# Semaphore waits with a zero target across the expert loops: primed store counters, skipped waits and a moved split wait

A Trainium2 kernel in raw Bass, reviewed for correctness before it was run.

## The reference

~~~python
import numpy as np
import jax
import jax.numpy as jnp
def _softmax(x, axis=-1):
    return jax.nn.softmax(x, axis=axis)
def _gelu(x):
    return jax.nn.gelu(x, approximate=True)
def _silu(x):
    return jax.nn.silu(x)
def _sigmoid(x):
    return jax.nn.sigmoid(x)
def _layernorm(x, axis=-1, eps=1e-05):
    m = jnp.mean(x, axis=axis, keepdims=True)
    v = jnp.var(x, axis=axis, keepdims=True)
    return (x - m) / jnp.sqrt(v + eps)
def _scatter_add(tgt, idx, src, axis=0):
    return tgt.at[idx].add(src)
def _segment_sum(src, seg, n):
    return jax.ops.segment_sum(src, seg, n)
kernel_name = 'mk_macaron_d1_jaxref_r4_72dc9d'
def setup_inputs(seed: int=0):
    np.random.seed(seed)
    _w = jnp.asarray
    def _L0_attn_setup():
        import jax, jax.numpy as jnp
        import numpy as np
        D_MODEL, D_K, D_V, N_HEADS = (256, 64, 64, 16)
        B, T = (4, 512)
        def _xavier(key, shape, gain):
            fan_in, fan_out = (shape[0], shape[1])
            a = gain * np.sqrt(6.0 / (fan_in + fan_out))
            return jax.random.uniform(key, shape, jnp.float32, -a, a)
        key = jax.random.key(seed)
        ks = jax.random.split(key, 6)
        H, dk, dv, d = (N_HEADS, D_K, D_V, D_MODEL)
        return {'x': jax.random.normal(ks[0], (B, T, d), jnp.float32), 'W_q': _xavier(ks[1], (d, H * dk), 0.1), 'W_k': _xavier(ks[2], (d, H * dk), 0.1), 'W_v': _xavier(ks[3], (d, H * dv), 0.1), 'W_gate': _xavier(ks[4], (d, H * dk), 0.01), 'b_gate': jnp.full((H * dk,), 3.0, jnp.float32), 'W_o': _xavier(ks[5], (H * dv, d), 0.1)}
    _L0_attn_in = _L0_attn_setup()
    def _L0_ffn_setup():
        import jax, jax.numpy as jnp
        import numpy as np
        B, T, C = (8, 512, 256)
        H = 1024
        E = 8
        K = 2
        LOAD_FACTOR = 1.2
        N_LAYER = 12
        def _get_expert_inputs(x, logits, expert_capacity):
            Tt = logits.shape[0]
            Cc = x.shape[1]
            top_k_logits, expert_indices = jax.lax.top_k(logits, K)
            expert_probs = jax.nn.softmax(top_k_logits, axis=-1)
            ei = jnp.swapaxes(expert_indices, 0, 1).ravel()
            one_hot = jax.nn.one_hot(ei, E, dtype=jnp.int32)
            pos = jnp.cumsum(one_hot, axis=0) * one_hot - 1
            pos = pos.reshape(-1, Tt, E)
            pos = jnp.swapaxes(pos, 0, 1)
            pos = jnp.max(pos, axis=2)
            ei = jnp.swapaxes(ei.reshape(-1, Tt), 0, 1)
            buf = jnp.zeros((E, expert_capacity, Cc), x.dtype)
            xr = jnp.repeat(x, K, axis=0)
            expert_inputs = buf.at[ei.ravel(), pos.ravel()].add(xr)
            return (expert_probs, pos, ei, expert_inputs)
        key = jax.random.key(seed)
        ks = jax.random.split(key, 9)
        std = 0.02
        proj_std = 0.02 * (2 * N_LAYER) ** (-0.5)
        return {'x': jax.random.normal(ks[0], (B, T, C), jnp.float32), 'router_w': jax.random.normal(ks[1], (C, E), jnp.float32) * std, 'router_b': jnp.zeros((E,), jnp.float32), 'w_c_fc': jax.random.normal(ks[2], (E, C, H), jnp.float32) * std, 'b_c_fc': jnp.zeros((E, 1, H), jnp.float32), 'w_gate': jax.random.normal(ks[3], (E, C, H), jnp.float32) * std, 'b_gate': jnp.zeros((E, 1, H), jnp.float32), 'w_c_proj': jax.random.normal(ks[4], (E, H, C), jnp.float32) * proj_std, 'b_c_proj': jnp.zeros((E, 1, C), jnp.float32)}
    _L0_ffn_in = _L0_ffn_setup()
    _d = {'L0_attn_x': _L0_attn_in['x'], 'L0_attn_W_q': _L0_attn_in['W_q'], 'L0_attn_W_k': _L0_attn_in['W_k'], 'L0_attn_W_v': _L0_attn_in['W_v'], 'L0_attn_W_gate': _L0_attn_in['W_gate'], 'L0_attn_b_gate': _L0_attn_in['b_gate'], 'L0_attn_W_o': _L0_attn_in['W_o'], 'L0_ffn_router_w': _L0_ffn_in['router_w'], 'L0_ffn_router_b': _L0_ffn_in['router_b'], 'L0_ffn_w_c_fc': _L0_ffn_in['w_c_fc'], 'L0_ffn_b_c_fc': _L0_ffn_in['b_c_fc'], 'L0_ffn_w_gate': _L0_ffn_in['w_gate'], 'L0_ffn_b_gate': _L0_ffn_in['b_gate'], 'L0_ffn_w_c_proj': _L0_ffn_in['w_c_proj'], 'L0_ffn_b_c_proj': _L0_ffn_in['b_c_proj']}
    _x0 = _d['L0_attn_x']
    _d['L0_attn_x'] = jax.random.normal(jax.random.fold_in(jax.random.key(seed), 1), (1, 4096, 256), dtype=_x0.dtype)
    del _x0
    return _d
def reference(L0_attn_x, L0_attn_W_q, L0_attn_W_k, L0_attn_W_v, L0_attn_W_gate, L0_attn_b_gate, L0_attn_W_o, L0_ffn_router_w, L0_ffn_router_b, L0_ffn_w_c_fc, L0_ffn_b_c_fc, L0_ffn_w_gate, L0_ffn_b_gate, L0_ffn_w_c_proj, L0_ffn_b_c_proj):
    def _L0_attn_ref(x, W_q, W_k, W_v, W_gate, b_gate, W_o):
        import jax, jax.numpy as jnp
        import numpy as np
        D_MODEL, D_K, D_V, N_HEADS = (256, 64, 64, 16)
        B, T = (4, 512)
        def _xavier(key, shape, gain):
            fan_in, fan_out = (shape[0], shape[1])
            a = gain * np.sqrt(6.0 / (fan_in + fan_out))
            return jax.random.uniform(key, shape, jnp.float32, -a, a)
        Bn, Tn, d = x.shape
        H, dk, dv = (N_HEADS, D_K, D_V)
        q = (x @ W_q).reshape(Bn, Tn, H, dk)
        k = (x @ W_k).reshape(Bn, Tn, H, dk)
        v = (x @ W_v).reshape(Bn, Tn, H, dv)
        a = jax.nn.sigmoid(x @ W_gate + b_gate).reshape(Bn, Tn, H, dk)
        def step(S, qkva):
            q_t, k_t, v_t, a_t = qkva
            S = a_t[..., None] * S + k_t[..., None] * v_t[..., None, :]
            o_t = jnp.einsum('bhk,bhkv->bhv', q_t, S)
            return (S, o_t)
        S0 = jnp.zeros((Bn, H, dk, dv), x.dtype)
        qs = jnp.moveaxis(q, 1, 0)
        ks_ = jnp.moveaxis(k, 1, 0)
        vs = jnp.moveaxis(v, 1, 0)
        as_ = jnp.moveaxis(a, 1, 0)
        _, outs = jax.lax.scan(step, S0, (qs, ks_, vs, as_))
        out = jnp.moveaxis(outs, 0, 1).reshape(Bn, Tn, H * dv)
        return out @ W_o
    def _L0_ffn_ref(x, router_w, router_b, w_c_fc, b_c_fc, w_gate, b_gate, w_c_proj, b_c_proj):
        import jax, jax.numpy as jnp
        import numpy as np
        B, T, C = (8, 512, 256)
        H = 1024
        E = 8
        K = 2
        LOAD_FACTOR = 1.2
        N_LAYER = 12
        def _get_expert_inputs(x, logits, expert_capacity):
            Tt = logits.shape[0]
            Cc = x.shape[1]
            top_k_logits, expert_indices = jax.lax.top_k(logits, K)
            expert_probs = jax.nn.softmax(top_k_logits, axis=-1)
            ei = jnp.swapaxes(expert_indices, 0, 1).ravel()
            one_hot = jax.nn.one_hot(ei, E, dtype=jnp.int32)
            pos = jnp.cumsum(one_hot, axis=0) * one_hot - 1
            pos = pos.reshape(-1, Tt, E)
            pos = jnp.swapaxes(pos, 0, 1)
            pos = jnp.max(pos, axis=2)
            ei = jnp.swapaxes(ei.reshape(-1, Tt), 0, 1)
            buf = jnp.zeros((E, expert_capacity, Cc), x.dtype)
            xr = jnp.repeat(x, K, axis=0)
            expert_inputs = buf.at[ei.ravel(), pos.ravel()].add(xr)
            return (expert_probs, pos, ei, expert_inputs)
        Bb, Tt, Cc = x.shape
        logits = jnp.einsum('btc,ce->bte', x, router_w) + router_b
        cap = int(LOAD_FACTOR * K * Tt // E)
        probs, pos, idx, einp = jax.vmap(lambda xb, lb: _get_expert_inputs(xb, lb, cap))(x, logits)
        if Bb % E == 0:
            t = einp.reshape(E, Bb // E, E, cap, Cc)
            t = jnp.swapaxes(t, 0, 2)
        else:
            t = jnp.swapaxes(einp, 0, 1)
        einp2 = t.reshape(E, Bb * cap, Cc)
        h = jnp.einsum('eti,eih->eth', einp2, w_c_fc) + b_c_fc
        g = jnp.einsum('eti,eih->eth', einp2, w_gate) + b_gate
        o = jnp.einsum('eth,eho->eto', jax.nn.silu(h * g), w_c_proj) + b_c_proj
        if Bb % E == 0:
            o = o.reshape(E, Bb // E, E, cap, Cc)
            o = jnp.swapaxes(o, 0, 2)
            o = o.reshape(Bb, E, cap, Cc)
        else:
            o = o.reshape(E, Bb, cap, Cc)
            o = jnp.swapaxes(o, 0, 1)
        def collect(eo, i, p, pr):
            sel = eo[i, p]
            return jnp.sum(pr[..., None] * sel, axis=1)
        return jax.vmap(collect)(o, idx, pos, probs)
    x = L0_attn_x
    x = x + 0.5 * _L0_ffn_ref(_layernorm(x, axis=-1), L0_ffn_router_w, L0_ffn_router_b, L0_ffn_w_c_fc, L0_ffn_b_c_fc, L0_ffn_w_gate, L0_ffn_b_gate, L0_ffn_w_c_proj, L0_ffn_b_c_proj)
    x = x + _L0_attn_ref(_layernorm(x, axis=-1), L0_attn_W_q, L0_attn_W_k, L0_attn_W_v, L0_attn_W_gate, L0_attn_b_gate, L0_attn_W_o)
    x = x + 0.5 * _L0_ffn_ref(_layernorm(x, axis=-1), L0_ffn_router_w, L0_ffn_router_b, L0_ffn_w_c_fc, L0_ffn_b_c_fc, L0_ffn_w_gate, L0_ffn_b_gate, L0_ffn_w_c_proj, L0_ffn_b_c_proj)
    return x
_drawn_inputs = setup_inputs
def setup_inputs(seed=0):
    import zlib
    import numpy as np
    out = dict(_drawn_inputs(seed))
    spreads = {'L0_attn_b_gate': (3.0, 0.6),
     'L0_ffn_router_b': (0.0, 0.1),
     'L0_ffn_b_c_fc': (0.0, 0.8),
     'L0_ffn_b_gate': (0.0, 0.8),
     'L0_ffn_b_c_proj': (0.0, 0.1)}
    factors = {'L0_attn_W_q': 8.0,
     'L0_attn_W_k': 8.0,
     'L0_attn_W_v': 8.0,
     'L0_attn_W_gate': 64.0,
     'L0_attn_W_o': 8.0,
     'L0_ffn_w_c_fc': 8.0,
     'L0_ffn_w_gate': 8.0,
     'L0_ffn_w_c_proj': 8.0}
    for name, (base, spread) in spreads.items():
        noise = np.random.default_rng([zlib.crc32(name.encode()), seed]).standard_normal(out[name].shape)
        drawn = base * np.exp(spread * noise) if base else spread * noise
        out[name] = jnp.asarray(drawn.astype(out[name].dtype))
    for name, factor in factors.items():
        out[name] = (out[name] * factor).astype(out[name].dtype)
    return out
~~~

## The kernel before

This version passed the check below.

Parts that the change does not touch are left out, as marked.

~~~python
from contextlib import ExitStack
import concourse.bass as bass
from concourse import mybir
ALU = mybir.AluOpType
ACT = mybir.ActivationFunctionType
AX_X = mybir.AxisListType.X
F32 = mybir.dt.float32
F32R = mybir.dt.float32r
BF16 = mybir.dt.bfloat16
U32 = mybir.dt.uint32
P = 128
T = 4096
C = 256
KC = C // P
TILES = T // P
EPS = 1e-5
E = 8
TOPK = 2
HID = 1024
HJ = HID // P
CAP = int(1.2 * TOPK * T // E)
ROWS = E * CAP
PICKS = TOPK * TILES
SKIP = 1 << 17
BIG = 1e30
GROUPS = [(s, min(512, CAP - s)) for s in range(0, CAP, 512)]
GROUP_TILES = [[(o, min(P, n - o)) for o in range(0, n, P)] for _, n in GROUPS]
Y_TILES = sum(len(t) for t in GROUP_TILES)
NG = len(GROUPS)
UNITS = NG * HJ
HEADS = 16
DH = 64
NPAIR = HEADS * DH // P
SUPER = 4
NSUP = TILES // SUPER
QUARTERS = 4
QT = TILES // QUARTERS
SW = SUPER * P
HALF = P // 2
LIMIT = 80.0
BLOCKS = [(0, q * QT, QT) for q in range(QUARTERS)] + [(1, 0, TILES)]
CLEAR_ROWS = 8
CLEAR = CLEAR_ROWS * P
CLEARS = -(-ROWS // CLEAR)
CONSTS = 5
ATT_CLEARS = 8
RING = 16
assert ROWS % CLEAR_ROWS == 0 and NG == 3 and Y_TILES % 2 == 0
class Steps:
    def __init__(self, eng, sem):
        self.eng, self.sem, self.base, self.n = eng, sem, 0, 0
    def after(self, ins):
        ins.then_inc(self.sem, 1)
        self.n += 1
        self.eng.wait_ge(self.sem, self.base + self.n)
    def loop(self, lo, hi, per, body):
        start = self.base + self.n
        with self.eng.Fori(lo, hi) as i:
            self.base, self.n = start + (i - lo) * per, 0
            body(i)
            assert self.n == per, (self.n, per)
        self.base, self.n = start + (hi - lo) * per, 0
def macaron(nc, x_in, w_q, w_k, w_v, w_gate, b_gate, w_o, router_w, router_b,
            w_fc, b_fc, w_g, b_g, w_proj, b_proj, out):
    with ExitStack() as ctx:
        def sb(name, shape, dt=F32):
            return ctx.enter_context(nc.sbuf_tensor(name, shape, dt))
        def sem(name):
            return ctx.enter_context(nc.semaphore(name))
        expert_in = nc.dram_tensor("expert_in", (ROWS, C), F32, kind="Internal").ap()
        expert_out = nc.dram_tensor("expert_out", (ROWS, C), F32, kind="Internal").ap()
# ... lines 72 to 156 left out
        bank = [ctx.enter_context(nc.psum_tensor(f"bank{i}", [P, 512], F32)) for i in range(8)]
# ... lines 158 to 177 left out
        slots_made = sem("slots_made")
        scattered = [sem(f"scattered{i}") for i in range(4)]
        fc_staged = sem("fc_staged")
        proj_staged = sem("proj_staged")
        fc_hi_made, fc_split = sem("fc_hi_made"), sem("fc_split")
        proj_hi_made, proj_split = sem("proj_hi_made"), sem("proj_split")
        bias_loaded = sem("bias_loaded")
        xg_loaded = [sem("xg_loaded0"), sem("xg_loaded1")]
        xg_turned = sem("xg_turned")
        xt_hi_made, xt_split = sem("xt_hi_made"), sem("xt_split")
        up_done = sem("up_done")
        g_copied = sem("g_copied")
        hg_made = sem("hg_made")
        silu_made = sem("silu_made")
        s_hi_made, s_split = sem("s_hi_made"), sem("s_split")
        y_done = sem("y_done")
        y_copied = sem("y_copied")
        y_stored = [sem("y_stored0"), sem("y_stored1")]
        rows_got = [sem(f"rows_got{i}") for i in range(RING)]
        row1_added, combined = sem("row1_added"), sem("combined")
        aw_staged = [sem(f"aw_staged{i}") for i in range(5)]
        aw_hi_made, aw_split = sem("aw_hi_made"), sem("aw_split")
        stats4_made, var4_made = sem("stats4_made"), sem("var4_made")
        log_var4_made, rstd4_made = sem("log_var4_made"), sem("rstd4_made")
        att_cleared = sem("att_cleared")
        xna_made, xna_turned = sem("xna_made"), sem("xna_turned")
        xa_hi_made, xa_split = sem("xa_hi_made"), sem("xa_split")
        z_done, q_done, k_done = sem("z_done"), sem("q_done"), sem("k_done")
        z_used, log_made, log_summed = sem("z_used"), sem("log_made"), sem("log_summed")
        near_made, far_made, qk_made = sem("near_made"), sem("far_made"), sem("qk_made")
        v_done, v_copied = sem("v_done"), sem("v_copied")
        k_turned, kdt_copied = sem("k_turned"), sem("kdt_copied")
        scores_done, prob_made = sem("scores_done"), sem("prob_made")
        kv_done, state_ready, state_kept = sem("kv_done"), sem("state_ready"), sem("state_kept")
        o_done, ot_hi_made, ot_split = sem("o_done"), sem("ot_hi_made"), sem("ot_split")
        wo_done, wo_added = sem("wo_done"), sem("wo_added")
        stored = sem("stored")
        block = ctx.enter_context(nc.Block())
        def as_f32(ap):
            return ap.bitcast(F32)
        def has_last_group(eng, e):
            return eng.value_load(long[0:1, bass.ds(e, 1)], min_val=0, max_val=1)
        def passes(hi_lo_a, hi_lo_b):
            (ah, al), (bh, bl) = hi_lo_a, hi_lo_b
            return [(ah, bh), (ah, bl), (al, bh)]
        tok = "(i p) c -> p i c"
        @block.sync
        def _(sp):
            sp.dma_start(router[:], router_w.rearrange("(a p) e -> p a e", p=P)).then_inc(small_loaded, 16)
            sp.dma_start(router_bias[:], router_b.rearrange("(a e) -> a e", a=1).to_broadcast([P, E])).then_inc(small_loaded, 16)
            sp.dma_start(rows[0:E * HJ, 0:P], b_fc.rearrange("e a (j p) -> (e a j) p", p=P)).then_inc(small_loaded, 16)
            sp.dma_start(rows[0:E * HJ, P:2 * P], b_g.rearrange("e a (j p) -> (e a j) p", p=P)).then_inc(small_loaded, 16)
            sp.dma_start(rows[0:NPAIR, 2 * P:3 * P], b_gate.rearrange("(j p) -> j p", p=P)).then_inc(small_loaded, 16)
            for i in range(4):
                n = TILES // 4
                sp.dma_start(x[:, i * n:(i + 1) * n, :],
                             x_in[0, i * n * P:(i + 1) * n * P, :].rearrange(tok, p=P)).then_inc(x_loaded[i], 16)
            sp.wait_ge(zero_made, 1)
            for at in range(0, ROWS, CLEAR):
                n = min(CLEAR, ROWS - at) // CLEAR_ROWS
                sp.dma_start(expert_in[at:at + n * CLEAR_ROWS, :].rearrange("(p a) c -> p (a c)", a=CLEAR_ROWS),
                             as_f32(halves[0:n, 0:CLEAR_ROWS * C])).then_inc(cleared, 16)
            def load_rows(r, e, n):
                u = r * E + e
                sp.wait_ge(xg_turned, [u * NG, u * NG, u * NG + 1][n])
                buf = n % 2
                s, m = GROUPS[n]
                full = m // P
                at = e * CAP + s
                sp.dma_start(xg[buf][:, 0:full, :],
                             expert_in[bass.ds(at, full * P), :].rearrange(tok, p=P)).then_inc(xg_loaded[buf], 16)
                if m % P:
                    sp.dma_start(xg[buf][0:m % P, full, :],
                                 expert_in[bass.ds(at + full * P, m % P), :]).then_inc(xg_loaded[buf], 16)
            def stage_fc(r, e):
                sp.wait_ge(fc_split, (r * E + e) * 8)
                sp.dma_start(raw_fc, w_fc[e].rearrange("(a p) n -> p a n", p=P)).then_inc(fc_staged, 16)
                sp.dma_start(raw_g, w_g[e].rearrange("(a p) n -> p a n", p=P)).then_inc(fc_staged, 16)
            def stage_proj(r, e):
                sp.wait_ge(proj_split, (r * E + e) * 4)
                sp.dma_start(raw_proj, w_proj[e].rearrange("(a p) n -> p a n", p=P)).then_inc(proj_staged, 16)
            def load_bias(r, e):
                sp.dma_start(y_bias, b_proj[e].to_broadcast([P, C])).then_inc(bias_loaded, 16)
            def store_y(r, e, t):
                u = r * E + e
                sp.wait_ge(y_copied, u * Y_TILES + t + 1)
                n = t // 4 if t < 8 else 2
                o, m = GROUP_TILES[n][t - 4 * n]
                at = e * CAP + GROUPS[n][0] + o
                sp.dma_start(expert_out[bass.ds(at, m), :], y_sb[0:m, t % 2, :]).then_inc(y_stored[t % 2], 16)
            def stage_attention(n, *producer):
                w = (w_q, w_k, w_gate, w_v, w_o)[n]
                sp.wait_ge(*producer)
                sp.dma_start(raw_w[n].rearrange("p (a n) -> p a n", a=w.shape[0] // P),
                             w.rearrange("(a p) n -> p a n", p=P)).then_inc(aw_staged[n], 16)
            def expert(r, e, last):
                load_rows(r, e, 2)
                if not last:
                    stage_fc(r, e + 1)
                    stage_proj(r, e + 1)
                elif r == 0:
                    stage_attention(0, fc_split, E * 8)
                    stage_attention(1, fc_split, E * 8)
                    stage_attention(2, proj_split, E * 4)
                    stage_attention(3, xg_turned, E * NG)
                for t in range(4):
                    store_y(r, e, t)
                if not last:
                    load_rows(r, e + 1, 0)
                    load_rows(r, e + 1, 1)
                elif r == 0:
                    stage_attention(4, s_split, E * UNITS)
                for t in range(4, Y_TILES):
                    store_y(r, e, t)
                if not last:
                    load_bias(r, e + 1)
            for r in range(2):
                quarter = (r + 1) * TOPK * QT * 16
# ... lines 296 to 300 left out
                sp.wait_ge(scattered[3], quarter)
                load_rows(r, 0, 0)
                load_rows(r, 0, 1)
                load_bias(r, 0)
                with sp.Fori(0, E - 1) as e:
                    expert(r, e, False)
                expert(r, E - 1, True)
            with sp.Fori(0, TILES) as i:
                sp.wait_ge(combined, TILES + i + 1)
                sp.dma_start(out[0, bass.ds(i * P, P), :], x[:, bass.ds(i, 1), :].rearrange("p a c -> p (a c)")).then_inc(stored, 16)
            sp.wait_ge(stored, TILES * 16)
        @block.gpsimd
        def _(pool):
            steps = Steps(pool, pool_steps)
            steps.after(nc.gpsimd.memset(ident[:], 0.0))
            steps.after(nc.gpsimd.memset(causal[:], 1.0))
            steps.after(nc.gpsimd.memset(before[:], 1.0))
            nc.gpsimd.affine_select(out=ident[:], in_=ident[:], compare_op=ALU.not_equal, fill=1.0, base=0,
                                    pattern=[[-1, P]], channel_multiplier=1).then_inc(consts_made, 1)
            nc.gpsimd.affine_select(out=causal[:], in_=causal[:], compare_op=ALU.is_ge, fill=0.0, base=0,
                                    pattern=[[1, P]], channel_multiplier=-1).then_inc(consts_made, 1)
            nc.gpsimd.affine_select(out=before[:], in_=before[:], compare_op=ALU.is_gt, fill=0.0, base=0,
                                    pattern=[[1, P]], channel_multiplier=-1).then_inc(consts_made, 1)
            nc.gpsimd.memset(limit[:], LIMIT).then_inc(consts_made, 1)
            nc.gpsimd.iota(rank[:], [[-1, E]], base=E, channel_multiplier=0,
                           allow_small_or_imprecise_dtypes=True).then_inc(consts_made, 1)
            for r in range(2):
                for n, (k, first, tiles) in enumerate(BLOCKS):
                    pool.wait_ge(slots_made, r * len(BLOCKS) + n + 1)
                    if r == 0 and n == 0:
                        pool.wait_ge(cleared, CLEARS * 16)
                    for i in range(first, first + tiles):
                        j = k * TILES + i
                        pool.indirect_dma_start(expert_in,
                                                bass.IndirectOffsetOnAxis(ap=write_slot[:, j:j + 1], axis=0),
                                                xn[:, i, :], None, bounds_check=ROWS - 1,
                                                oob_is_err=False).then_inc(scattered[i // QT], 16)
                for b in range(2):
                    pool.wait_ge(y_stored[b], (r + 1) * E * Y_TILES // 2 * 16)
                ring, buffers = (SUPER, got4) if r == 0 else (RING, got)
                for i in range(TILES):
                    if i >= ring:
                        pool.wait_ge(combined, r * TILES + i - ring + 1)
                    for k in range(TOPK):
                        j = k * TILES + i
                        pool.indirect_dma_start(buffers[:, i % ring, k, :], None, expert_out,
                                                bass.IndirectOffsetOnAxis(ap=read_slot[:, j:j + 1], axis=0)
                                                ).then_inc(rows_got[i % ring], 16)
        @block.tensor
        def _(pe):
            pe.wait_ge(consts_made, CONSTS)
            pe.wait_ge(small_loaded, 16 * 5)
            for n, (k, at) in enumerate(((E * HJ, 0), (E * HJ, P), (NPAIR, 2 * P))):
                pe.transpose(bank[n][:, 0:k], rows[0:k, at:at + P], ident[0:k, 0:k]).then_inc(bias_turned, 1)
            def route(r):
                def turn_xn(s):
                    pe.wait_ge(xn_made, (r * NSUP + s + 1) * SUPER)
                    for kc in range(KC):
                        for b in range(SUPER):
                            m = pe.transpose(bank[6 * (s % 2) + kc][:, b * P:(b + 1) * P],
                                             xn[:, s * SUPER + b, kc * P:(kc + 1) * P], ident[:])
                    m.then_inc(xn_turned, 1)
                def count(n):
                    k, first, tiles = BLOCKS[n]
                    cols = slice((k * TILES + first) * E, (k * TILES + first + tiles) * E)
                    pe.wait_ge(hot_made[k], r * QUARTERS + (QUARTERS if k else n + 1))
                    if n:
                        pe.wait_ge(slots_made, r * len(BLOCKS) + n)
                    pe.matmul(bank[3][:, cols], before[:], hot[:, cols], start=True, stop=True)
                    pe.matmul(bank[4][:, cols], ones, hot[:, cols], start=True, stop=True).then_inc(counted, 1)
                turn_xn(0)
                for s in range(NSUP):
                    if s + 1 < NSUP:
                        turn_xn(s + 1)
                    pe.wait_ge(xnt_copied, (r * NSUP + s + 1) * KC)
                    for b in range(SUPER):
                        i = s * SUPER + b
                        for kc in range(KC):
                            m = pe.matmul(bank[(2, 5)[i // QT % 2]][:, i * E:(i + 1) * E], xnt[s % 2][:, kc, b * P:(b + 1) * P],
                                          router[:, kc, :], start=(kc == 0), stop=(kc == KC - 1))
                    m.then_inc(logits_done, 1)
                    if s > 1 and s % 2:
                        count(s // 2 - 1)
                count(QUARTERS - 1)
                count(QUARTERS)
            def turn(r, e, n):
                u = r * E + e
                buf = n % 2
                pe.wait_ge(xg_loaded[buf], [u * 48 + 16, u * 16 + 16, u * 48 + 48][n])
                pe.wait_ge(xt_split, u * NG + n)
                for kc in range(KC):
                    for i, (o, m) in enumerate(GROUP_TILES[n]):
                        t = pe.transpose(bank[6 + kc][:, o:o + m], xg[buf][0:m, i, kc * P:(kc + 1) * P],
                                         ident[0:m, 0:m])
                t.then_inc(xg_turned, 1)
            def up(r, e, n, js):
                u = r * E + e
                buf, w = n % 2, GROUPS[n][1]
                if js[0] == 0:
                    pe.wait_ge(xt_split, u * NG + n + 1)
                    if n == 0:
                        pe.wait_ge(fc_split, u * 8 + 8)
                for j in js:
                    unit = n * HJ + j
                    b = unit % 2
                    if unit >= 2:
                        pe.wait_ge(hg_made, u * UNITS + unit - 1)
                    for at, hi_lo in ((0, (fc_hi, fc_lo)), (2, (gw_hi, gw_lo))):
                        ps = [(kc, a, v) for kc in range(KC) for a, v in passes(hi_lo, (xt_hi[buf], xt_lo[buf]))]
                        for i, (kc, a, v) in enumerate(ps):
                            m = pe.matmul(bank[at + b][:, 0:w], a[:, kc, j * P:(j + 1) * P], v[:, kc, 0:w],
                                          start=(i == 0), stop=(i == len(ps) - 1))
                    m.then_inc(up_done, 1)
            def down(r, e, n):
                u = r * E + e
                buf = n % 2
                pe.wait_ge(s_split, u * UNITS + (n + 1) * HJ)
                if n == 0:
                    pe.wait_ge(proj_split, u * 4 + 4)
                for i, (o, m) in enumerate(GROUP_TILES[n]):
                    t = 4 * n + i
                    if t >= 2:
                        pe.wait_ge(y_copied, u * Y_TILES + t - 1)
                    ps = [(j, a, v) for j in range(HJ)
                          for a, v in passes((s_hi[buf], s_lo[buf]), (pr_hi, pr_lo))]
                    for k, (j, a, v) in enumerate(ps):
                        mm = pe.matmul(bank[4 + t % 2][0:m, 0:C], a[:, j, o:o + m], v[:, j, :],
                                       start=(k == 0), stop=(k == len(ps) - 1))
                    mm.then_inc(y_done, 1)
            def expert(r, e, last):
# ... lines 431 to 443 left out
                down(r, e, 1)
                if not last:
                    turn(r, e + 1, 0)
                with pe.If(last_group):
# ... lines 448 to 450 left out
            def attention():
# ... lines 452 to 483 left out
                def scores(s, g):
                    G = s * NPAIR + g
# ... lines 486 to 497 left out
                def additions(s, g):
                    G = s * NPAIR + g
# ... lines 500 to 509 left out
                def outputs(s, g):
                    G = s * NPAIR + g
# ... lines 512 to 534 left out
                def supertile(s, last):
                    for g in range(NPAIR):
                        G = s * NPAIR + g
# ... lines 538 to 542 left out
                        scores(s, g)
                        if g + 1 == NPAIR and not last:
                            turn_x(s + 1)
                        if g == 0:
# ... lines 547 to 550 left out
                        if 0 < g < NPAIR - 1:
                            project_qk(s, g + 1)
                    if not last:
                        pe.wait_ge(xa_split, (s + 1) * KC + KC)
                        project_z(s + 1, 0)
                        project_qk(s + 1, 0)
                    outputs(s, NPAIR - 1)
                    out_projection(s)
                    if not last:
                        values(s + 1)
                        pe.wait_ge(wo_added, s * SUPER + SUPER)
# ... lines 562 to 582 left out
        def _(act):
# ... lines 584 to 589 left out
            def route(r):
                if r:
                    deviation(QUARTERS + 1, slice(0, TILES))
                for s in range(NSUP):
                    if r == 0 and s % 2 == 0:
                        for q in range(0 if s == 0 else s // 2 + 1, min(s // 2 + 2, QUARTERS)):
                            deviation(q + 1, slice(q * QT, q * QT + QT))
# ... lines 597 to 609 left out
            def turned(r, e, n):
                w, buf = GROUPS[n][1], n % 2
                act.wait_ge(xg_turned, (r * E + e) * NG + n + 1)
                for kc in range(KC):
                    copy(xt_hi[buf][:, kc, 0:w], bank[6 + kc][:, 0:w]).then_inc(xt_hi_made, 1)
            def expert(r, e, last):
                u = r * E + e
                def gate(unit):
                    w, b, j = GROUPS[unit // HJ][1], unit % 2, unit % HJ
                    act.wait_ge(up_done, u * UNITS + unit + 1)
                    nc.scalar.activation(g_sb[b][:, 0:w], bank[2 + b][:, 0:w], ACT.Identity,
                                         bias=bias_now[:, j:j + 1]).then_inc(g_copied, 1)
                def silu(unit):
                    n, j, b = unit // HJ, unit % HJ, unit % 2
                    w = GROUPS[n][1]
                    act.wait_ge(hg_made, u * UNITS + unit + 1)
                    nc.scalar.activation(hg[b][:, 0:w], hg[b][:, 0:w], ACT.Silu).then_inc(silu_made, 1)
                    act.wait_ge(silu_made, u * UNITS + unit + 1)
                    copy(s_hi[n % 2][:, j, 0:w], hg[b][:, 0:w]).then_inc(s_hi_made, 1)
                def units(lo, hi):
# ... lines 630 to 642 left out
                with act.If(has_last_group(act, e)):
                    units(2 * HJ, UNITS)
                with act.Else():
                    act.drain().then_inc(g_copied, HJ)
                    act.drain().then_inc(silu_made, HJ)
                    act.drain().then_inc(s_hi_made, HJ)
                if not last:
                    act.wait_ge(fc_staged, u * 32 + 64)
                    for k in range(8):
# ... lines 652 to 656 left out
            def attention():
                act.wait_ge(y_done, E * Y_TILES)
                for n in range(2, 5):
                    split_attention(n)
# ... lines 661 to 670 left out
                def log_decay(s, g, first=False):
                    G = s * NPAIR + g
                    act.wait_ge(z_done, G + 1)
                    if not first:
                        act.wait_ge(qk_made, G)
                    gate = far[:, :, :, 0:HALF]
# ... lines 677 to 680 left out
                def decays(s, g):
                    G = s * NPAIR + g
# ... lines 683 to 699 left out
                def supertile(s, last):
                    for g in range(NPAIR):
                        if 0 < g < NPAIR - 1:
                            log_decay(s, g + 1)
                        if g == SUPER + 1 and not last:
                            log_variance(s + 1)
                        turned_keys(s, g)
                        if g + 1 < NPAIR:
                            decays(s, g + 1)
                        elif not last:
                            split_x(s + 1)
                        if g:
                            split_o(s, g - 1)
                        if g == SUPER + 1 and not last:
                            inverse_deviation(s + 1)
                    if not last:
                        log_decay(s + 1, 0)
                    split_o(s, NPAIR - 1)
                    if not last:
                        decays(s + 1, 0)
                        values(s + 1)
# ... lines 721 to 742 left out
        def _(dve):
# ... lines 744 to 770 left out
            def choose(of, k, q):
# ... lines 772 to 774 left out
                t, found = top[k], best[:, k * TILES + q * QT:k * TILES + q * QT + QT]
                steps.after(v.tensor_reduce(t, of, AX_X, ALU.max))
                steps.after(v.tensor_tensor(chosen, of, t.unsqueeze(2).to_broadcast(wide_), ALU.is_equal))
                steps.after(v.tensor_tensor(chosen, chosen, ranks, ALU.mult))
                steps.after(v.tensor_reduce(found, chosen, AX_X, ALU.max))
                steps.after(v.tensor_tensor(chosen, ranks, found.unsqueeze(2).to_broadcast(wide_), ALU.is_equal))
                if k == 0:
# ... lines 782 to 844 left out
                rows_of(1)
                for q in range(QUARTERS):
                    if q + 2 < QUARTERS:
                        rows_of(q + 2)
                    choices(r, q)
                    give_slots(r, q)
                set_resume(TILES)
                give_slots(r, QUARTERS)
                v.tensor_scalar(long[:], given[(QUARTERS + 1) % 2][0:1, :], float(GROUPS[-1][0]), None,
                                ALU.is_gt).then_inc(long_made, 1)
                dve.wait_ge(long_made, r + 1)
                dve.wait_ge(exp_made, r + 1)
                steps.after(v.tensor_scalar(weight1[:], weight2[:], 1.0, None, ALU.add))
                steps.after(v.reciprocal(weight1[:], weight1[:]))
                steps.after(v.scalar_tensor_tensor(weight2[:], weight2[:], 0.5, weight1[:], ALU.mult, ALU.mult))
                steps.after(v.tensor_scalar(weight1[:], weight1[:], 0.5, None, ALU.mult))
            def split_fc(done, k):
                raw, hi, lo = ((raw_fc, fc_hi, fc_lo), (raw_g, gw_hi, gw_lo))[k // 4]
                at = (slice(None), k % 4 // 2, slice(k % 2 * 512, k % 2 * 512 + 512))
                dve.wait_ge(fc_hi_made, done + k + 1)
                v.tensor_tensor(lo[at], raw[at], as_f32(hi[at]), ALU.subtract).then_inc(fc_split, 1)
            def split_attention(n):
                w = (wq, wk, wz, wv, wo)[n]
                dve.wait_ge(aw_hi_made, n + 1)
                v.tensor_tensor(w[1].rearrange("p a n -> p (a n)"), raw_w[n],
                                as_f32(w[0].rearrange("p a n -> p (a n)")), ALU.subtract).then_inc(aw_split, 1)
            def turned(r, e, n):
                w, buf = GROUPS[n][1], n % 2
                for kc in range(KC):
                    dve.wait_ge(xt_hi_made, ((r * E + e) * NG + n) * KC + kc + 1)
                    i = v.tensor_tensor(xt_lo[buf][:, kc, 0:w], bank[6 + kc][:, 0:w],
                                        as_f32(xt_hi[buf][:, kc, 0:w]), ALU.subtract)
                i.then_inc(xt_split, 1)
            def expert(r, e, last):
                u = r * E + e
                def product(unit):
                    w, b, col = GROUPS[unit // HJ][1], unit % 2, e * HJ + unit % HJ
                    dve.wait_ge(g_copied, u * UNITS + unit + 1)
                    if unit != 1:
                        dve.wait_ge(s_split, u * UNITS + max(unit - 1, 0))
                    v.scalar_tensor_tensor(hg[b][:, 0:w], bank[b][:, 0:w], bias_fc[:, bass.ds(col, 1)],
                                           g_sb[b][:, 0:w], ALU.add, ALU.mult).then_inc(hg_made, 1)
                def low(unit):
                    n, j, b = unit // HJ, unit % HJ, unit % 2
                    w, buf = GROUPS[n][1], n % 2
                    dve.wait_ge(s_hi_made, u * UNITS + unit + 1)
                    v.tensor_tensor(s_lo[buf][:, j, 0:w], hg[b][:, 0:w], as_f32(s_hi[buf][:, j, 0:w]),
                                    ALU.subtract).then_inc(s_split, 1)
                def project_low(k):
                    dve.wait_ge(proj_hi_made, u * 4 + k + 1)
                    at = (slice(None), slice(2 * k, 2 * k + 2), slice(None))
                    v.tensor_tensor(pr_lo[at], raw_proj[at], as_f32(pr_hi[at]), ALU.subtract).then_inc(proj_split, 1)
                def y_out(t):
                    n = t // 4 if t < 8 else 2
                    m = GROUP_TILES[n][t - 4 * n][1]
                    dve.wait_ge(y_done, u * Y_TILES + t + 1)
                    dve.wait_ge(y_stored[t % 2], (u * (Y_TILES // 2) + t // 2) * 16)
                    v.tensor_tensor(y_sb[0:m, t % 2, :], bank[4 + t % 2][0:m, 0:C], y_bias[0:m, :],
                                    ALU.add).then_inc(y_copied, 1)
                v.tensor_scalar(bias_now[:], bias_g[:, bass.ds(e * HJ, HJ)], 1.0, None, ALU.mult
                                ).then_inc(bias_set, 1)
                dve.wait_ge(bias_loaded, u * 16 + 16)
                for unit in range(2 * HJ):
                    product(unit)
                    if unit:
                        low(unit - 1)
                    if unit in (HJ // 2 + 1, HJ + HJ // 2 + 1):
                        turned(r, e, unit // HJ + 1)
                    if 2 <= unit < 6:
                        project_low(unit - 2)
                low(2 * HJ - 1)
                for t in range(4):
                    y_out(t)
                with dve.If(has_last_group(dve, e)):
                    for unit in range(2 * HJ, UNITS):
                        product(unit)
                        if unit > 2 * HJ:
                            low(unit - 1)
                    low(UNITS - 1)
                with dve.Else():
                    dve.drain().then_inc(hg_made, HJ)
                    dve.drain().then_inc(s_split, HJ)
                for t in range(4, Y_TILES):
                    if not last and t < 8:
                        split_fc(u * 8 + 8, 2 * (t - 4))
                        split_fc(u * 8 + 8, 2 * (t - 4) + 1)
                    if not last and t == 8:
                        turned(r, e + 1, 0)
                    if last and r == 0 and t in (6, 8):
                        split_attention((t - 6) // 2)
                    y_out(t)
            def add_rows(r, i, got_rows):
                for k, w in enumerate((weight1, weight2)):
                    ins = v.scalar_tensor_tensor(tile_of(x, i), got_rows[:, k, :], w[:, bass.ds(i, 1)],
                                                 tile_of(x, i), ALU.mult, ALU.add)
                    if k == 0:
                        ins.then_inc(row1_added, 1)
                        dve.wait_ge(row1_added, r * TILES + i + 1)
                    else:
                        ins.then_inc(combined, 1)
            def combine_last():
                with dve.Fori(0, TILES // RING) as o:
                    for b in range(RING):
                        before = TILES // SUPER if b < SUPER else 0
                        dve.wait_ge(rows_got[b], (before + o + 1) * TOPK * 16)
                        add_rows(1, o * RING + b, got[:, b, :, :])
            def attention():
                for n in range(2, 5):
                    split_attention(n)
                dve.wait_ge(aw_split, 5)
                v.memset(state, 0.0).then_inc(att_cleared, 1)
                v.memset(state_in, 0.0).then_inc(att_cleared, 1)
                v.memset(carry[:, :, 0:1], 0.0).then_inc(att_cleared, 1)
                v.memset(bank[7][:, 0:DH * (SUPER + 2)], 0.0).then_inc(att_cleared, 1)
                for t in (near, far):
                    v.memset(t[:, :, 0, HALF:HALF + 1], 1.0).then_inc(att_cleared, 1)
                for h in range(2):
                    v.memset(prob[h][HALF:P, :, 0:HALF], 0.0).then_inc(att_cleared, 1)
                dve.wait_ge(att_cleared, ATT_CLEARS)
                lower, upper = slice(0, HALF), slice(HALF, P)
                def combine(s, b):
                    dve.wait_ge(rows_got[b], (s + 1) * TOPK * 16)
                    add_rows(0, s * SUPER + b, got4[:, b, :, :])
                def statistics(s, b):
                    i = s * SUPER + b
                    dve.wait_ge(combined, i + 1)
                    dve.sem_inc(x_settled, 1)
                    v.bn_stats(stats_now[:, b, :], tile_of(x, i)).then_inc(stats4_made, 1)
                def variances(s):
# ... lines 974 to 996 left out
                def scaled(s, g):
                    G = s * NPAIR + g
# ... lines 999 to 1011 left out
                def mask(s, g):
                    G = s * NPAIR + g
# ... lines 1014 to 1024 left out
                def chain(s, g):
                    G = s * NPAIR + g
# ... lines 1027 to 1049 left out
                def supertile(s, last):
                    for g in range(NPAIR):
                        if g:
                            chain(s, g - 1)
                        if g + 1 < NPAIR:
                            sum_logs(s, g + 1)
                        elif not last:
                            split_x(s + 1)
                        if not last:
                            if 0 < g <= SUPER:
                                statistics(s + 1, g - 1)
# ... lines 1061 to 1067 left out
                        if g + 1 < NPAIR:
                            scaled(s, g + 1)
                            if g:
                                split_o(s, g - 1)
                        if g == SUPER + 1 and not last:
                            refine_deviation(s + 1)
                    chain(s, NPAIR - 1)
                    split_o(s, NPAIR - 2)
                    if not last:
                        sum_logs(s + 1, 0)
                    split_o(s, NPAIR - 1)
                    if not last:
                        scaled(s + 1, 0)
                    for b in range(SUPER):
                        add_output(s, b)
                    for b in range(SUPER):
                        i = s * SUPER + b
                        dve.wait_ge(wo_added, i + 1)
                        dve.sem_inc(x_settled, 1)
                        tile_stats(i).then_inc(stats_made, 1)
                for b in range(SUPER):
# ... lines 1089 to 1110 left out
_INS = ["L0_attn_x", "L0_attn_W_q", "L0_attn_W_k", "L0_attn_W_v", "L0_attn_W_gate", "L0_attn_b_gate",
        "L0_attn_W_o", "L0_ffn_router_w", "L0_ffn_router_b", "L0_ffn_w_c_fc", "L0_ffn_b_c_fc",
        "L0_ffn_w_gate", "L0_ffn_b_gate", "L0_ffn_w_c_proj", "L0_ffn_b_c_proj"]
def kernel(**inputs):
# ... lines 1115 to 1119 left out
    for name in _INS:
        a = _np.ascontiguousarray(inputs[name])
        arrays[f"in_{name}"] = a
        args.append(nc.dram_tensor(f"in_{name}", a.shape, mybir.dt.from_np(a.dtype), kind="ExternalInput").ap())
    args.append(nc.dram_tensor("out_x", (1, T, C), F32, kind="ExternalOutput").ap())
# ... lines 1125 to 1128 left out
~~~

## The change

The version removes every wait whose target is zero, whether the zero is a Python constant or the first-trip value of a loop expression. Constant zeros are skipped by a helper, `wait_past`. The two `y_stored` counters are raised by one DMA's worth at the start, so all their waits move up by 16. The wait that guarded `hg` at the first unit of an expert now stands at the end of the previous expert, where its target is always positive.

~~~diff
--- before.py
+++ after.py
@@ -212,8 +212,11 @@
         o_done, ot_hi_made, ot_split = sem("o_done"), sem("ot_hi_made"), sem("ot_split")
         wo_done, wo_added = sem("wo_done"), sem("wo_added")
         stored = sem("stored")
         block = ctx.enter_context(nc.Block())
+        def wait_past(eng, sem_, value):
+            if not (isinstance(value, int) and value == 0):
+                eng.wait_ge(sem_, value)
         def as_f32(ap):
             return ap.bitcast(F32)
         def has_last_group(eng, e):
             return eng.value_load(long[0:1, bass.ds(e, 1)], min_val=0, max_val=1)
@@ -227,8 +230,10 @@
             sp.dma_start(router_bias[:], router_b.rearrange("(a e) -> a e", a=1).to_broadcast([P, E])).then_inc(small_loaded, 16)
             sp.dma_start(rows[0:E * HJ, 0:P], b_fc.rearrange("e a (j p) -> (e a j) p", p=P)).then_inc(small_loaded, 16)
             sp.dma_start(rows[0:E * HJ, P:2 * P], b_g.rearrange("e a (j p) -> (e a j) p", p=P)).then_inc(small_loaded, 16)
             sp.dma_start(rows[0:NPAIR, 2 * P:3 * P], b_gate.rearrange("(j p) -> j p", p=P)).then_inc(small_loaded, 16)
+            for b in range(2):
+                sp.sem_inc(y_stored[b], 16)
             for i in range(4):
                 n = TILES // 4
                 sp.dma_start(x[:, i * n:(i + 1) * n, :],
                              x_in[0, i * n * P:(i + 1) * n * P, :].rearrange(tok, p=P)).then_inc(x_loaded[i], 16)
@@ -238,9 +243,9 @@
                 sp.dma_start(expert_in[at:at + n * CLEAR_ROWS, :].rearrange("(p a) c -> p (a c)", a=CLEAR_ROWS),
                              as_f32(halves[0:n, 0:CLEAR_ROWS * C])).then_inc(cleared, 16)
             def load_rows(r, e, n):
                 u = r * E + e
-                sp.wait_ge(xg_turned, [u * NG, u * NG, u * NG + 1][n])
+                wait_past(sp, xg_turned, [u * NG, u * NG, u * NG + 1][n])
                 buf = n % 2
                 s, m = GROUPS[n]
                 full = m // P
                 at = e * CAP + s
@@ -249,13 +254,13 @@
                 if m % P:
                     sp.dma_start(xg[buf][0:m % P, full, :],
                                  expert_in[bass.ds(at + full * P, m % P), :]).then_inc(xg_loaded[buf], 16)
             def stage_fc(r, e):
-                sp.wait_ge(fc_split, (r * E + e) * 8)
+                wait_past(sp, fc_split, (r * E + e) * 8)
                 sp.dma_start(raw_fc, w_fc[e].rearrange("(a p) n -> p a n", p=P)).then_inc(fc_staged, 16)
                 sp.dma_start(raw_g, w_g[e].rearrange("(a p) n -> p a n", p=P)).then_inc(fc_staged, 16)
             def stage_proj(r, e):
-                sp.wait_ge(proj_split, (r * E + e) * 4)
+                wait_past(sp, proj_split, (r * E + e) * 4)
                 sp.dma_start(raw_proj, w_proj[e].rearrange("(a p) n -> p a n", p=P)).then_inc(proj_staged, 16)
             def load_bias(r, e):
                 sp.dma_start(y_bias, b_proj[e].to_broadcast([P, C])).then_inc(bias_loaded, 16)
             def store_y(r, e, t):
@@ -335,9 +340,9 @@
                                                 bass.IndirectOffsetOnAxis(ap=write_slot[:, j:j + 1], axis=0),
                                                 xn[:, i, :], None, bounds_check=ROWS - 1,
                                                 oob_is_err=False).then_inc(scattered[i // QT], 16)
                 for b in range(2):
-                    pool.wait_ge(y_stored[b], (r + 1) * E * Y_TILES // 2 * 16)
+                    pool.wait_ge(y_stored[b], ((r + 1) * E * Y_TILES // 2 + 1) * 16)
                 ring, buffers = (SUPER, got4) if r == 0 else (RING, got)
                 for i in range(TILES):
                     if i >= ring:
                         pool.wait_ge(combined, r * TILES + i - ring + 1)
@@ -386,9 +391,9 @@
             def turn(r, e, n):
                 u = r * E + e
                 buf = n % 2
                 pe.wait_ge(xg_loaded[buf], [u * 48 + 16, u * 16 + 16, u * 48 + 48][n])
-                pe.wait_ge(xt_split, u * NG + n)
+                wait_past(pe, xt_split, u * NG + n)
                 for kc in range(KC):
                     for i, (o, m) in enumerate(GROUP_TILES[n]):
                         t = pe.transpose(bank[6 + kc][:, o:o + m], xg[buf][0:m, i, kc * P:(kc + 1) * P],
                                          ident[0:m, 0:m])
@@ -879,10 +884,10 @@
                 u = r * E + e
                 def product(unit):
                     w, b, col = GROUPS[unit // HJ][1], unit % 2, e * HJ + unit % HJ
                     dve.wait_ge(g_copied, u * UNITS + unit + 1)
-                    if unit != 1:
-                        dve.wait_ge(s_split, u * UNITS + max(unit - 1, 0))
+                    if unit >= 2:
+                        dve.wait_ge(s_split, u * UNITS + unit - 1)
                     v.scalar_tensor_tensor(hg[b][:, 0:w], bank[b][:, 0:w], bias_fc[:, bass.ds(col, 1)],
                                            g_sb[b][:, 0:w], ALU.add, ALU.mult).then_inc(hg_made, 1)
                 def low(unit):
                     n, j, b = unit // HJ, unit % HJ, unit % 2
@@ -897,9 +902,9 @@
                 def y_out(t):
                     n = t // 4 if t < 8 else 2
                     m = GROUP_TILES[n][t - 4 * n][1]
                     dve.wait_ge(y_done, u * Y_TILES + t + 1)
-                    dve.wait_ge(y_stored[t % 2], (u * (Y_TILES // 2) + t // 2) * 16)
+                    dve.wait_ge(y_stored[t % 2], (u * (Y_TILES // 2) + t // 2 + 1) * 16)
                     v.tensor_tensor(y_sb[0:m, t % 2, :], bank[4 + t % 2][0:m, 0:C], y_bias[0:m, :],
                                     ALU.add).then_inc(y_copied, 1)
                 v.tensor_scalar(bias_now[:], bias_g[:, bass.ds(e * HJ, HJ)], 1.0, None, ALU.mult
                                 ).then_inc(bias_set, 1)
@@ -923,8 +928,9 @@
                     low(UNITS - 1)
                 with dve.Else():
                     dve.drain().then_inc(hg_made, HJ)
                     dve.drain().then_inc(s_split, HJ)
+                dve.wait_ge(s_split, (u + 1) * UNITS)
                 for t in range(4, Y_TILES):
                     if not last and t < 8:
                         split_fc(u * 8 + 8, 2 * (t - 4))
                         split_fc(u * 8 + 8, 2 * (t - 4) + 1)
~~~

## The check

The check is the build for the chip, then a run in the instruction-level simulator with its race detector on. The run must end, and the outputs must be finite and agree with the reference within bounds. The ways it can end:

A. it passes
B. a data race: two accesses to the same memory (SBUF, PSUM or DRAM) that nothing orders, a PSUM bank conflict among them
C. a semaphore race: a wait that different increments can meet, or an increment or clear that is not ordered with a wait and can change what the wait sees
D. deadlock or hang: instructions wait on each other for ever, whether the build finds the cycle, the simulator stops, or the run times out
E. NaN or inf turns up in an output or on the way
F. wrong values: finite, but they differ from the reference by more than the check allows
G. a read of memory that was never written or still holds another tile's data, or an access out of bounds
H. the build refuses the kernel: no space, an operand or instruction that the hardware rules do not allow, or a check of the builder such as low-precision accumulation
I. the chip stops the program with an error

## The review, before the run

Constants used below: CAP = 1228, group widths 512, 512 and 204, NG = 3, Y_TILES = 10, UNITS = 24, HJ = 8.

**y_stored (least trust).** `sp.sem_inc(y_stored[b], 16)` runs once per parity, outside every loop. Each expert then stores five tiles of each parity, 16 counts each.
- `y_out(t)` now waits for `(u * 5 + t // 2 + 1) * 16`. At u = 0, t = 0 or 1 the target is 16, which only the priming can supply: the first store waits on `y_copied`, which `y_out` itself raises.
- At t = 2 the target is 32, the priming plus all of store 0. At u = 1, t = 0 it is 96, the priming plus five stores, so the t = 8 store of the previous expert has landed.
- Only one store per parity is in flight. `store_y(t + 2)` waits for `y_copied`, whose producer waited for store t. Partial DMA increments from two stores therefore cannot mix to meet a target.
- Pool waits for `((r + 1) * E * Y_TILES // 2 + 1) * 16`: 656 for r = 0 and 1296 for r = 1. These equal 16 + 40·16 and 16 + 80·16. No r = 1 store can come early, since r = 1 routing needs the r = 0 gathers.
- Every visible user of `y_stored` was shifted: `y_out`, the pool wait and nothing else.

The remaining doubt is an engine increment on a semaphore that DMAs also raise. The Trainium skill's DMA page advises a dedicated semaphore that is zero at first DMA use. The priming breaks that advice literally. It is nevertheless ordered before the first store through DVE's wait and `y_copied`, and it keeps multiples of 16. `dve.sem_inc(x_settled, 1)` shows that the call exists with this form. A builder refusal is possible but unsupported by the shown code.

**Skipped waits.** `wait_past` drops a wait only for a Python int equal to 0, which any counter already meets.
- In `load_rows`, `stage_fc`, `stage_proj` and `turn`, this is only the first expert of r = 0.
- Inside the `Fori`, the staging and next-expert calls use `e + 1`, while group-2 loads and later-group turns add a positive constant. Those targets are symbolic and positive, so their waits stay.
- For r = 1, `u` is at least 8, so the wait stays.

**hg reuse.** The old wait at unit 0 was `s_split >= u * UNITS`. It covered DVE's `low(22)` and `low(23)` and, through `s_hi_made`, ACT's in-place Silu and copy. The new `dve.wait_ge(s_split, (u + 1) * UNITS)` follows the `If`/`Else` of the previous expert on the same engine, so it precedes the next `product(0)` and `product(1)`.
- The first expert has no earlier `hg` reader in the expert code.
- For unit >= 2 the target is unchanged: `u * UNITS + unit - 1`, so `product(2)` waits for `low(0)`.
- The r = 0 to r = 1 transition is covered, because the last expert also executes the new wait.

**Deadlock at the new wait.** With the last group taken, 24 `low` calls precede it. Otherwise 16 `low` calls plus `dve.drain().then_inc(s_split, HJ)` give 16 + 8 = 24. All are earlier DVE instructions, so no other engine has to advance after it. The target (u + 1)·24 needs all of them, so no subset can meet it.

**Register value after the branch.** The target equals the value used by `low(UNITS - 1)` inside the `If`. Reusing a register set only in that branch would be wrong on the `Else` path. Nothing in the code shows such reuse; the targets are ordinary affine expressions like the ones already present.

**Other buffers.** `bias_now`, `y_bias`, `xg`, `xt_hi`/`xt_lo` and PSUM banks 0 to 7 keep their positive-target guards. `y_sb` keeps the same two-slot distance after the shift. No shape, dtype, address or arithmetic changes, so numerics and initialisation are those of the passing version.

Chances: A 86%, B 3%, C 4%, D 2%, E 0.5%, F 1%, G 0.5%, H 2.5%, I 0.5%.

Forecast: A.

## The result

The version passed the check.

## Which parts matter

Each of these was run through the same check:

- the change without its part at lines 253 to 257 (from `sp.wait_ge(fc_split, (r * E + e) * 8)`) of the kernel before: passed the check
- the change without its part at lines 390 to 884 (from `pe.wait_ge(xt_split, u * NG + n)`) of the kernel before: passed the check

## Why

The counts below use CAP = 1228, Y_TILES = 10, UNITS = 24 and HJ = 8. The pass and the two runs with a part left out are the evidence; every slip named below is not run.

**`y_stored`.** `sp.sem_inc(y_stored[b], 16)` runs once per parity, before any loop. Each expert adds five stores of 16 per parity.
- The first `y_out` of a parity waits for 16. Only the priming can supply that, because `store_y` waits for `y_copied`, which `y_out` raises.
- For t = 2 of the first expert the target is (0 + 1 + 1) · 16 = 32, the priming plus the whole of store 0. So at most one store per parity is in flight when a wait is met, and partial increments of two DMAs cannot fill a target.
- Pool waits for `((r + 1) * E * Y_TILES // 2 + 1) * 16`, that is 656 and then 1296. These are 16 + 40·16 and 16 + 80·16, so every store has landed before the gathers read `expert_out`.

Small slips here would break it.
- With pool left at 640, the priming plus 39 stores would meet the wait, and the last store of each parity could still be writing rows that a gather reads.
- With `y_out` left unshifted, t = 2 would wait for 16. The priming already supplies that, so `y_sb` could be overwritten while store 0 reads it.
- A priming of 1 would deadlock. On DVE, `y_out` holds its `y_stored` wait ahead of its add to `y_copied`. On the sync engine, `store_y` holds its `y_copied` wait ahead of the DMA that raises `y_stored`. DVE would wait for a store, and the store for DVE.

**`hg` between experts.** The next `product(0)` overwrites `hg[0]`.
- The new `dve.wait_ge(s_split, (u + 1) * UNITS)` stands after the `If`/`Else` and earlier on the same engine.
- When the last group is taken, 24 `low` calls raise the count. Otherwise 16 `low` calls and `dve.drain().then_inc(s_split, HJ)` give 16 + 8 = 24. All are needed, so no subset meets the wait, and all precede it on DVE.
- Each `low` waits for `s_hi_made`, so ACT's Silu and copy on `hg` are covered too.
- The target equals what the next expert's unit 0 used to wait for: `u * UNITS` with u one larger. The r = 0 to r = 1 step is included, at 192 in both forms.
- For units from 2 on, `max(unit - 1, 0)` is `unit - 1`, so those targets do not change.
- A target of `u * UNITS` at the new place would already be met, and would guard nothing.

**`wait_past`.** It drops a wait only for a Python int equal to 0, which any counter meets. A loop expression is not an int and keeps its wait.

**The runs.** Putting back the plain waits in `stage_fc` and `stage_proj` passed. So did putting back those in `turn` and `product`. Those parts are not needed for the pass, and these zero-target waits are harmless to this check, as the version before also shows.

No run leaves out the priming, either shift or the new wait. That the priming and the shifts are needed rests on counting. Whether the new wait is needed is not shown: `y_out` waits on `y_done`, which `down` raises after its own wait on `s_split`, so that chain may already order `low` before the next `product(0)`; the last group's part on PE is in the omitted lines. Some users of these semaphores could lie in the omitted lines; the full pass speaks for them only as a whole.

## On a chip

The Trainium skill's page "DMA: Bandwidth & Descriptors" tells authors to dedicate a semaphore to DMA and to have it at 0 at first DMA use. Here an engine raises `y_stored` to 16 before the first store, and the simulator pass does not show how a chip takes that. Nothing shown says whether the removed zero-target waits make any difference on a chip.

## The review in hindsight

The forecast was right. The deciding step was to count `y_stored` from the priming on: "At u = 0, t = 0 or 1 the target is 16, which only the priming can supply", followed by the argument that one store per parity is in flight. That shuts out both a target met by mixed partial increments and a missed store at the pool wait.

The second deciding step was the branch count for the moved wait, "16 + 8 = 24", checked on both sides of `has_last_group`, with the remark that every increment precedes the wait on the same engine.

It also named the literal departure from the advice on DMA semaphores and gave it only a small chance of refusal, since a `sem_inc` call of this form, on another engine and by 1, already stood in the passing kernel. It limited its claim about users of `y_stored` to the visible ones, which fits the omitted lines. No real flaw stands out.

## What to carry to other kernels

When a semaphore is primed, add the same amount to every wait on it, and check the first wait, a middle one and the final total with numbers. Where DMAs raise it, priming breaks the rule of 0 at first DMA use, and this pass does not clear that for a chip; also show that partial increments of two DMAs cannot fill a target, for example because at most one is in flight when a wait is met, or because the wait's target is the total of all issued: the Trainium skill says intermediate counts do not tell which bytes have landed. When a wait moves past a branch, count its increments on both paths and confirm that they stand before it.
